# A change to a kernel

A Trainium2 kernel in raw Bass for eight cores. Each change is traced through the code before it is run; then its result is given, and at the end why.

## The inputs

From the reference program:

~~~python
kernel_name = 'mk_recurrent_d2_jaxref_1024_9b3c95'
~~~

The reference program's inputs, by name, type and shape, before any split over the cores:

~~~text
L0_attn_x: float32 [8, 4096, 1024]
L0_attn_Wk: float32 [1024, 1024]
L0_attn_Wv: float32 [1024, 1024]
L0_attn_Wr: float32 [1024, 1024]
L0_attn_Wo: float32 [1024, 1024]
L0_attn_time_decay: float32 [1024]
L0_attn_time_first: float32 [1024]
L0_ffn_w_gate: int32 [3072, 1024]
L0_ffn_w_up: int32 [3072, 1024]
L0_ffn_w_down: int32 [1024, 3072]
L1_attn_guidance_trajectories: float32 [512, 1024]
L1_ffn_weight: float32 [1024, 1024]
~~~

## The kernel

This version passes the check below. Parts that the changes do not touch are left out, as marked.

~~~python
import contextlib
import numpy as np
import ml_dtypes
import concourse.bass as bass
import concourse.mybir as mybir
from concourse.bass_utils import run_bass_kernel_spmd
F32 = mybir.dt.float32
BF16 = mybir.dt.bfloat16
I32 = mybir.dt.int32
AF = mybir.ActivationFunctionType
ALU = mybir.AluOpType
AX = mybir.AxisListType.X
S, D, HID, G = 4096, 1024, 3072, 512
T = 512
NT = T // 128
NCH = S // T
DB = D // 128
HB = HID // 128
GB = G // 128
NU = 28
NR = 4
XO = 8
KVR_BANKS = (6, 7, 0, 1, 2, 3)
def _r(t, pat, **kw):
    return t.rearrange(pat, **kw)
def window_weights():
    W = 8
    def pw(s, k):
        if s - W + k < 0 or s < 1:
            return 0.0
        w = min(s, W)
        j = k - (W - w)
        return 0.1 + 0.9 * j / (w - 1) if w > 1 else 0.1
    mcat = np.zeros((128, 256), np.float64)
    mfirst = np.zeros((128, 128), np.float64)
    for s in range(128):
        for k in range(W):
            j = s - W + 1 + k
            if j >= 0:
                mcat[j, s] = pw(128 + s, k)
                mfirst[j, s] = pw(s, k)
            else:
                mcat[128 + j, 128 + s] = pw(128 + s, k)
    return mcat.astype(np.float32), mfirst.astype(np.float32)
def build_fused():
    nc = bass.Bass("TRN2", target_bir_lowering=False)
    def dram(name, shape, dt, kind="ExternalInput"):
        return nc.dram_tensor(name, shape, dt, kind=kind).ap()
    x_in = dram("x", [S, D], F32)
    w_kvr = dram("w_kvr", [8, 128, 3072], F32)
    w_gu = dram("w_gu", [12, 128, 4096], I32)
    w_o = dram("w_o", [2, 128, 4096], F32)
    w_d = dram("w_d", [6, 128, 4096], I32)
    td_c = dram("td_c", [128, DB], F32)
    tf_c = dram("tf_c", [128, DB], F32)
    guid_d = dram("guid", [G, D], F32)
    wlT_d = dram("wlT", [D, D], F32)
    ident_d = dram("ident", [128, 128], BF16)
    mcat_d = dram("mcat", [128, 256], F32)
    mfirst_d = dram("mfirst", [128, 128], F32)
    ones_d = dram("ones", [128, 128], F32)
    out_d = dram("out", [S, D], F32, "ExternalOutput")
    b_kvr = dram("b_kvr", [8, 128, 3072], BF16, "Internal")
    b_gu = dram("b_gu", [12, 128, 4096], BF16, "Internal")
    b_o = dram("b_o", [2, 128, 4096], BF16, "Internal")
    b_d = dram("b_d", [6, 128, 4096], BF16, "Internal")
    es = contextlib.ExitStack()
    sbt = lambda name, shape, dt: es.enter_context(nc.sbuf_tensor(name, shape, dt))
    ring = [sbt("ring%d" % i, [128, 4096], BF16) for i in range(NR)]
    xbuf = [sbt("xa", [128, NT, D], F32), sbt("xb", [128, NT, D], F32)]
    xn0T = sbt("xn0T", [128, DB, T], BF16)
    kc = [sbt("kc%d" % i, [128, T], BF16) for i in range(2)]
    kvs = sbt("kvs", [128, 8, T], BF16)
    trs = sbt("trs", [128, DB, T], BF16)
    zs = [sbt("zs%d" % i, [128, T], F32) for i in range(2)]
    wkv = [sbt("wkv%d" % i, [128, T], BF16) for i in range(2)]
    h_sb = sbt("h", [128, HB, T], BF16)
    sgt = [sbt("sgt%d" % i, [128, T], BF16) for i in range(2)]
    g0 = [sbt("g0_%d" % i, [128, T], BF16) for i in range(2)]
    t1 = [sbt("t1_%d" % i, [128, T], BF16) for i in range(2)]
    xnt = [sbt("xnt%d" % i, [128, D], BF16) for i in range(2)]
    xn1T = sbt("xn1T", [128, DB, XO + T], BF16)
    eT = sbt("eT", [128, DB, T], BF16)
    dif = sbt("dif", [128, 5, D], BF16)
    exps = [sbt("exp%d" % i, [128, G], BF16) for i in range(2)]
    gwT = sbt("gwT", [128, GB, 128], BF16)
# ... lines 87 to 119 left out
    rsum = sbt("rsum", [128, 2], F32)
    gn2 = sbt("gn2", [128, GB], F32)
    ginv = sbt("ginv", [128, GB], F32)
    aw = sbt("aw", [128, DB], F32)
    awsum = sbt("awsum", [128, 1], F32)
    scaleB = sbt("scaleB", [128, 1], F32)
    rscB = sbt("rscB", [128, 1], F32)
    stmp = sbt("stmp", [128, 1], F32)
    ps = es.enter_context(nc.psum_tensor("ps", [128, 8, 512], F32))
    pt = [es_bank for es_bank in (ps[:, 4, :].bitcast(BF16), ps[:, 5, :].bitcast(BF16))]
    names = ["consts", "xin00", "xin01", "xin02", "xin03", "xin10", "xin11", "xin12", "xin13",
             "cl0", "cl1", "cl2", "cl3", "ld0", "ld1", "ld2", "ld3", "wb0", "wb1", "wb2", "wb3", "st0", "st1", "stg0", "stg1",
             "x0_tp", "x1_tp", "e_tp", "k_mm", "v_mm", "r_mm", "gate_mm", "up_mm", "o_mm", "du_mm", "dn_mm",
             "den_mm", "dots_mm", "gw_mm", "num_mm", "f1_mm", "g_tp", "tot_mm",
             "apre", "k_ev", "th_ev", "x0_ev", "x1_ev", "m2_a", "w_a", "sg_a", "exp_a", "g1_a", "s_ev", "g0_a",
             "gsq_a", "abs_a", "gt_ev",
             "dpre", "bs0_d", "bn0_d", "ap0_d", "t1_d", "x1_d", "bs1_d", "bn1_d", "ap1_d", "col_d", "kv_d",
             "e_d", "dif_ev", "den_d", "mc_d", "rs_d", "mg_d", "gw_ev", "tg_d", "h_d", "scan_d", "wkv_d", "out_d",
             "gnrm_d", "asum_d", "scl_d", "wp_d", "wl_d",
             "ppre", "pstep", "r0_p", "r1_p", "mag_p", "st_p", "x2_p", "ginv_p"]
    q = {n: es.enter_context(nc.semaphore(n)) for n in names}
    xin = [[q["xin%d%d" % (b, j)] for j in range(NT)] for b in range(2)]
    cl = [q["cl%d" % i] for i in range(NR)]
    ld = [q["ld%d" % i] for i in range(NR)]
    wb = [q["wb%d" % i] for i in range(NR)]
    st = [q["st0"], q["st1"]]
    stg = [q["stg0"], q["stg1"]]
    def unit_bf(u):
        if u < 8:
            return b_kvr[u], 3072
        if u < 20:
            return b_gu[u - 8], 4096
        if u in (20, 24):
            return b_o[(u - 20) // 4], 4096
        return b_d[u - 21 if u < 24 else u - 22], 4096
    def unit_in(u):
        if u < 8:
            return w_kvr[u]
        if u < 20:
            return w_gu[u - 8]
        if u in (20, 24):
            return w_o[(u - 20) // 4]
        return w_d[u - 21 if u < 24 else u - 22]
    def wait_landed(e, c, u):
        if c == 0:
            e.wait_ge(cl[u % NR], 16 * (u // NR + 1))
        else:
            e.wait_ge(ld[u % NR], 16 * (7 * (c - 1) + u // NR + 1))
    def wait_consumed(e, n):
        c, u = n // NU, n % NU
        if u < 8:
            e.wait_ge(q["r_mm"], 8 * c + u + 1)
        elif u < 20:
            e.wait_ge(q["up_mm"], 24 * c + 2 * (u - 8) + 2)
        elif u == 20 or u == 24:
            e.wait_ge(q["o_mm"], 8 * c + u - 16)
        elif u == 23 or u == 27:
            e.wait_ge(q["dn_mm"], 8 * c + u - 19)
        else:
            e.wait_ge(q["du_mm"], 4 * c + (u - 20 if u < 24 else u - 22))
    def xtile(c, j):
        return xbuf[c % 2][:, j, :]
    def prep_src(k):
        if k < 4:
            return guid_d[k * 128:(k + 1) * 128, :]
        i = (k - 4) % 8
        return wlT_d[i * 128:(i + 1) * 128, :]
    def sp(e):
        def load_x(c, j):
            r0 = c * T + j * 128
            e.dma_start(out=xtile(c, j), in_=x_in[r0:r0 + 128, :]).then_inc(xin[c % 2][j], 16)
        def store(t):
            e.wait_ge(q["x2_p"], t + 1)
            e.dma_start(out=out_d[t * 128:(t + 1) * 128, :], in_=tg[t % 2][:]).then_inc(st[t % 2], 16)
        for j in range(NT):
            load_x(0, j)
        for dst, src in ((identb[:], ident_d), (tdc[:], td_c), (tfc[:], tf_c), (mcat[:], mcat_d),
                         (mfirst[:], mfirst_d), (onesb[:], ones_d)):
            e.dma_start(out=dst, in_=src).then_inc(q["consts"], 16)
        for j in range(NT):
            load_x(1, j)
        for u in range(NU):
            dst, cols = unit_bf(u)
            wait_landed(e, 0, u)
            e.dma_start(out=dst, in_=ring[u % NR][:, 0:cols]).then_inc(wb[u % NR], 16)
        for c in range(1, NCH):
            for u in range(NU):
                src, cols = unit_bf(u)
                if c == 1 and u < NR:
                    e.wait_ge(wb[u], 16 * 7)
                wait_consumed(e, c * NU + u - NR)
                e.dma_start(out=ring[u % NR][:, 0:cols], in_=src).then_inc(ld[u % NR], 16)
                if u in (15, 18, 21, 24):
                    i = (u - 15) // 3
                    store(4 * (c - 1) + i)
                    if c + 1 < NCH:
                        load_x(c + 1, i)
        for i in range(NT):
            store(4 * (NCH - 1) + i)
        for b in range(2):
            e.wait_ge(st[b], 16 * 16)
    def pool(e):
        steps = [0]
        def fence(ins):
            ins.then_inc(q["pstep"], 1)
            steps[0] += 1
            e.wait_ge(q["pstep"], steps[0])
        def rsqrt(dst, v, n, done):
            y, a = py_[:, 0:n], pa_[:, 0:n]
            fence(e.tensor_tensor(y, v, mhalf[:, 0:n], ALU.pow))
            fence(e.tensor_tensor(a, y, y, ALU.mult))
            fence(e.tensor_tensor(a, a, v, ALU.mult))
            fence(e.tensor_scalar(a, a, -0.5, 1.5, ALU.mult, ALU.add))
            ins = e.tensor_tensor(dst, y, a, ALU.mult)
            if done is None:
                fence(ins)
            else:
                ins.then_inc(q[done], 1)
        def cast(u):
            _, cols = unit_bf(u)
            if u >= NR:
                wait_consumed(e, u - NR)
                e.wait_ge(wb[u % NR], 16 * (u // NR))
            e.dma_start(out=ring[u % NR][:, 0:cols], in_=unit_in(u)).then_inc(cl[u % NR], 16)
        def ln0_rstd(c, j):
            e.wait_ge(q["bn0_d"], 4 * c + j + 1)
            fence(e.tensor_scalar(pv_[:, 0:1], mv0[:, j, 1:2], 1e-5, None, ALU.add))
            rsqrt(rstd0[:, j:j + 1], pv_[:, 0:1], 1, "r0_p")
        def kvr(c):
# ... lines 249 to 254 left out
            if c > 1:
                e.wait_ge(q["den_mm"], c - 1)
                e.wait_ge(q["mg_d"], 4 * (c - 1))
                e.tensor_copy(w5[:, 0:1], w5[:, NT:NT + 1])
            e.wait_ge(q["m2_a"], 4 * c)
# ... lines 260 to 269 left out
        def ug(c):
            for i in range(NT if c > 0 else 0):
                t = 4 * (c - 1) + i
                e.wait_ge(q["tg_d"], t + 1)
                e.tensor_tensor(tg[t % 2][:], tg[t % 2][:], xtile(c - 1, i), ALU.add).then_inc(q["x2_p"], 1)
        e.memset(mhalf[:], -0.5)
# ... lines 276 to 281 left out
        for u in range(NR, NU):
# ... lines 283 to 288 left out
            if u == 23:
                for j in range(NT):
                    ln0_rstd(1, j)
        for c in range(1, NCH + 1):
            kvr(c)
            ug(c)
            if c + 1 < NCH:
                for j in range(NT):
                    ln0_rstd(c + 1, j)
    def pe(e):
        def flip(bank, src, done):
            for b in range(DB):
                m = e.transpose(pt[bank][:, b * 128:(b + 1) * 128], src(b), identb[:])
            m.then_inc(q[done], 1)
        def x0_flip(c, j):
            e.wait_ge(q["ap0_d"], 4 * c + j + 1)
            if j >= 2:
                e.wait_ge(q["x0_ev"], 4 * c + j - 1)
            elif c == 1:
                e.wait_ge(q["scl_d"], 3)
                e.wait_ge(q["gt_ev"], 4)
            elif c > 1:
                e.wait_ge(q["gw_ev"], 4 * (c - 2) + j + 3)
            flip(j % 2, lambda b: xnt[j % 2][:, b * 128:(b + 1) * 128], "x0_tp")
        def x1_flip(c, j):
            e.wait_ge(q["ap1_d"], 4 * c + j + 1)
            if j >= 2:
                e.wait_ge(q["x1_ev"], 4 * c + j - 1)
            elif c + 1 < NCH:
                e.wait_ge(q["x0_ev"], 4 * (c + 1) + j + 3)
            else:
                e.wait_ge(q["gw_ev"], 4 * (c - 1) + j + 3)
            flip(j % 2, lambda b: xnt[j % 2][:, b * 128:(b + 1) * 128], "x1_tp")
        def e_flip(c, j):
            e.wait_ge(q["e_d"], 4 * c + j + 1)
            if j >= 2:
                e.wait_ge(q["dif_ev"], 4 * c + j - 1)
            else:
                e.wait_ge(q["x1_ev"], 4 * c + j + 3)
            flip(j % 2, lambda b: eT[:, b, j * 128:(j + 1) * 128], "e_tp")
        def den(c):
            e.wait_ge(q["w_a"], c + 1)
            e.wait_ge(q["dif_ev"], 4 * c + 4)
            o = ps[:, 5, 0:NT]
            if c == 0:
                e.matmul(o[:, 0:1], mfirst[:], w5[:, 1:2], start=True, stop=True)
                e.matmul(o[:, 1:NT], mcat[:, 0:128], w5[:, 2:NT + 1], start=True, stop=False)
                m = e.matmul(o[:, 1:NT], mcat[:, 128:256], w5[:, 1:NT], start=False, stop=True)
            else:
                e.matmul(o, mcat[:, 0:128], w5[:, 1:NT + 1], start=True, stop=False)
                m = e.matmul(o, mcat[:, 128:256], w5[:, 0:NT], start=False, stop=True)
            m.then_inc(q["den_mm"], 1)
        def dots(c, i):
            if i == 0:
                e.wait_ge(q["dif_ev"], 4 * c + 4)
            elif i == 1:
                e.wait_ge(q["den_d"], 2 * c + 1)
            else:
                e.wait_ge(q["gw_ev"], 4 * c + i - 1)
            for b in range(DB):
                m = e.matmul(ps[:, 4 + i % 2, :], eT[:, b, i * 128:(i + 1) * 128], guid_nT[:, b, :],
                             start=(b == 0), stop=(b == DB - 1))
            m.then_inc(q["dots_mm"], 1)
        def f1(c, i, bank):
            t = 4 * c + i
            if bank == 6:
                if i > 0:
                    e.wait_ge(q["tg_d"], t)
                else:
                    e.wait_ge(q["k_ev"], 8 * (c + 1) + 7)
                    e.wait_ge(q["kv_d"], 8 * (c + 1) + 7)
            elif i >= 2:
                e.wait_ge(q["g1_a"], t - 1)
            if c == 0 and i == 0:
                e.wait_ge(q["wl_d"], 8)
            e.wait_ge(q["x1_ev"], t + 1)
            for b in range(DB):
                for h2 in range(2):
                    m = e.matmul(ps[:, bank + h2, :], xn1T[:, b, XO + i * 128:XO + (i + 1) * 128],
                                 wl_tern[:, b, h2 * 512:(h2 + 1) * 512], start=(b == 0), stop=(b == DB - 1))
            m.then_inc(q["f1_mm"], 1)
        def gws(c, i):
            t = 4 * c + i
            e.wait_ge(q["mg_d"], t + 1)
            for gi in range(GB):
                o = ps[:, 4 + i % 2, gi * 128:(gi + 1) * 128]
                m = e.matmul(o, exps[t % 2][:, gi * 128:(gi + 1) * 128], mg[t % 2][:, 0:128],
                             start=True, stop=(t == 0))
                if t > 0:
                    m = e.matmul(o, exps[1 - t % 2][:, gi * 128:(gi + 1) * 128],
                                 mg[1 - t % 2][:, 128:256], start=False, stop=True)
            m.then_inc(q["gw_mm"], 1)
        def num(c, i, own):
            t = 4 * c + i
            if own:
                if i > 0:
                    e.wait_ge(q["tg_d"], t)
                else:
                    e.wait_ge(q["s_ev"], 8 * (c + 1))
            else:
                e.wait_ge(q["g1_a"], t + 1)
            e.wait_ge(q["mc_d"], t + 1)
            for h2 in range(2):
                e.matmul(ps[:, 6 + h2, :], mc[t % 2][:, 0:128], dif[:, t % 5, h2 * 512:(h2 + 1) * 512],
                         start=True, stop=False)
            if t > 0:
                for h2 in range(2):
                    e.matmul(ps[0:32, 6 + h2, :], mc[1 - t % 2][:, 128:160],
                             dif[:, (t - 1) % 5, h2 * 512:(h2 + 1) * 512], start=False, stop=False)
            e.wait_ge(q["gw_ev"], t + 1)
            for gi in range(GB):
                for h2 in range(2):
                    m = e.matmul(ps[:, 6 + h2, :], gwT[:, gi, :], guidb[:, gi, h2 * 512:(h2 + 1) * 512],
                                 start=False, stop=(gi == GB - 1))
            m.then_inc(q["num_mm"], 1)
        def kvr(c):
            if c == NCH:
                for j in range(NT):
                    x1_flip(c - 1, j)
                f1(c - 1, 0, 0)
                for j in range(NT):
                    e_flip(c - 1, j)
                f1(c - 1, 1, 2)
                return
            e.wait_ge(q["x0_ev"], 4 * c + 4)
            for eb in range(DB):
                wait_landed(e, c, eb)
                wv = ring[eb % NR][:, 0:3072].rearrange("p (k i e) -> p k i e", k=3, i=DB)
                for k, done, evicted in ((0, "k_mm", "k_ev"), (1, "v_mm", "kv_d"), (2, "r_mm", "th_ev")):
                    n = 3 * eb + k
                    if n >= 6:
                        e.wait_ge(q[evicted], 8 * c + eb - 1)
                    elif c > 0 and n < 2:
                        e.wait_ge(q["s_ev"], 8 * c - 1 + n)
                    elif c > 0:
                        e.wait_ge(q["g0_a"], 8 * (c - 1) + 4 + n - 1)
                    for i in range(DB):
                        m = e.matmul(ps[:, KVR_BANKS[n % 6], :], wv[:, k, i, :], xn0T[:, i, :],
                                     start=(i == 0), stop=(i == DB - 1))
                    m.then_inc(q[done], 1)
                if c > 0:
                    if eb < 2:
                        x1_flip(c - 1, 2 * eb)
                        x1_flip(c - 1, 2 * eb + 1)
                    elif eb < 4:
                        e_flip(c - 1, 2 * eb - 4)
                        e_flip(c - 1, 2 * eb - 3)
        def ug(c):
            if c == NCH:
                L = c - 1
                den(L)
                dots(L, 0)
                dots(L, 1)
                gws(L, 0)
                num(L, 0, True)
                f1(L, 2, 0)
                dots(L, 2)
                gws(L, 1)
                num(L, 1, True)
# ... lines 448 to 454 left out
            for hb in range(HB):
# ... lines 456 to 458 left out
                wv = ring[u % NR][:].rearrange("p (b k i e) -> p b k i e", b=2, k=2, i=DB)
                for k, done, evicted in ((0, "gate_mm", "sg_a"), (1, "up_mm", "h_d")):
                    if hb >= 2:
                        e.wait_ge(q[evicted], 24 * c + hb - 1)
                    elif hb == 0 and k == 0:
                        e.wait_ge(q["th_ev"], 8 * c + 7)
                    elif hb == 0:
# ... lines 466 to 499 left out
        def od(c):
            for h2 in range(2):
                u = 20 + 4 * h2
                wait_landed(e, c, u)
                if h2 == 0:
                    e.wait_ge(q["out_d"], 8 * c + 8)
                wv = ring[u % NR][:].rearrange("p (i e) -> p i e", i=DB)
                for j in range(NT):
# ... lines 508 to 510 left out
                    elif c > 0:
                        e.wait_ge(q["tg_d"], 4 * c)
                    else:
                        e.wait_ge(q["kv_d"], 7)
                        e.wait_ge(q["k_ev"], 7)
                    for i in range(DB):
                        m = e.matmul(ps[:, 6 + j % 2, :], trs[:, i, j * 128:(j + 1) * 128], wv[:, i, :],
                                     start=(i == 0), stop=(i == DB - 1))
                    m.then_inc(q["o_mm"], 1)
                if h2 == 0:
                    e.wait_ge(q["h_d"], 24 * c + 24)
                elif c + 1 < NCH:
                    x0_flip(c + 1, 3)
                for v in range(3):
# ... lines 525 to 527 left out
                    for j in range(NT):
                        if v == 0 and h2 == 1:
                            e.wait_ge(q["g0_a"], 8 * c + j + 1)
                        for b in range(8):
                            m = e.matmul(ps[:, j, :], h_sb[:, 8 * v + b, j * 128:(j + 1) * 128], wv[:, b, :],
                                         start=(v == 0 and b == 0), stop=(v == 2 and b == 7))
                        if v == 2:
                            m.then_inc(q["dn_mm"], 1)
                        elif j == NT - 1:
                            m.then_inc(q["du_mm"], 1)
                    if h2 == 0 and c + 1 < NCH:
                        x0_flip(c + 1, v)
        e.wait_ge(q["consts"], 96)
        for j in range(NT):
            x0_flip(0, j)
        for c in range(NCH + 1):
            kvr(c)
            ug(c)
            if c < NCH:
                od(c)
    def dve(e):
        def ln0_stats(c, j):
            e.wait_ge(xin[c % 2][j], 16 * (c // 2 + 1))
            e.bn_stats(bst0[:, j, 0:6], xtile(c, j)[:, 0:512])
            e.bn_stats(bst0[:, j, 6:12], xtile(c, j)[:, 512:1024]).then_inc(q["bs0_d"], 1)
            e.wait_ge(q["bs0_d"], 4 * c + j + 1)
            e.bn_aggr(mv0[:, j, :], bst0[:, j, :]).then_inc(q["bn0_d"], 1)
        def ln0_apply(c, j):
            if j >= 2:
                e.wait_ge(q["x0_tp"], 4 * c + j - 1)
            elif c == 1:
                e.wait_ge(q["g_tp"], 4)
            elif c > 1:
                e.wait_ge(q["x1_tp"], 4 * (c - 2) + j + 3)
            e.wait_ge(q["r0_p"], 4 * c + j + 1)
            e.tensor_scalar(xnt[j % 2][:], xtile(c, j), mv0[:, j, 0:1], rstd0[:, j:j + 1],
                            ALU.subtract, ALU.mult).then_inc(q["ap0_d"], 1)
        def residual(c, h2, j):
            n = 8 * c + 4 * h2 + j
            half = slice(h2 * 512, (h2 + 1) * 512)
            e.wait_ge(q["g0_a"], n + 1)
            e.wait_ge(q["s_ev"], n + 1)
            e.tensor_tensor(t1[j % 2][:], kvs[:, 4 * h2 + j, :], g0[j % 2][:], ALU.mult).then_inc(q["t1_d"], 1)
            e.wait_ge(q["t1_d"], n + 1)
            e.tensor_tensor(xtile(c, j)[:, half], xtile(c, j)[:, half], t1[j % 2][:], ALU.add
                            ).then_inc(q["x1_d"], 1)
            e.wait_ge(q["x1_d"], n + 1)
            e.bn_stats(bst1[:, j, 6 * h2:6 * h2 + 6], xtile(c, j)[:, half]).then_inc(q["bs1_d"], 1)
            if h2 == 1:
                e.wait_ge(q["bs1_d"], n + 1)
                e.bn_aggr(mv1[:, j, :], bst1[:, j, :]).then_inc(q["bn1_d"], 1)
        def ln1_apply(c, j):
            if j >= 2:
                e.wait_ge(q["x1_tp"], 4 * c + j - 1)
            elif c + 1 < NCH:
                e.wait_ge(q["x0_tp"], 4 * (c + 1) + j + 3)
            e.wait_ge(q["r1_p"], 4 * c + j + 1)
            e.tensor_scalar(xnt[j % 2][:], xtile(c, j), mv1[:, j, 0:1], rstd1[:, j:j + 1],
                            ALU.subtract, ALU.mult).then_inc(q["ap1_d"], 1)
        def diffs(c, j):
            e.wait_ge(q["x1_ev"], 4 * c + j + 1)
            a = XO + j * 128
            e.tensor_tensor(eT[:, :, j * 128:(j + 1) * 128], xn1T[:, :, a:a + 128], xn1T[:, :, a - 1:a + 127],
                            ALU.subtract).then_inc(q["e_d"], 1)
        def dif_evict(c, j):
            t = 4 * c + j
            e.wait_ge(q["e_tp"], t + 1)
            e.tensor_copy(dif[:, t % 5, :], pt[j % 2]).then_inc(q["dif_ev"], 1)
        def kv(c, eb):
            e.wait_ge(q["k_ev"], 8 * c + eb + 1)
            e.wait_ge(q["v_mm"], 8 * c + eb + 1)
            e.tensor_tensor(kvs[:, eb, :], ps[:, KVR_BANKS[(3 * eb + 1) % 6], :], kc[eb % 2][:], ALU.mult
                            ).then_inc(q["kv_d"], 1)
        def recur(c, eb):
            n = 8 * c + eb
            z = zs[eb % 2]
            e.wait_ge(q["kv_d"], n + 1)
            e.tensor_tensor_scan(z[:], dec[:, eb:eb + 1].broadcast_to([128, T]), kvs[:, eb, :],
                                 zcarry[:, eb:eb + 1], ALU.mult, ALU.add).then_inc(q["scan_d"], 1)
            e.wait_ge(q["scan_d"], n + 1)
            e.scalar_tensor_tensor(wkv[eb % 2][:, 0:1], kvs[:, eb, 0:1], eu[:, eb:eb + 1], zcarry[:, eb:eb + 1],
                                   ALU.mult, ALU.add)
            e.scalar_tensor_tensor(wkv[eb % 2][:, 1:T], kvs[:, eb, 1:T], eu[:, eb:eb + 1], z[:, 0:T - 1],
                                   ALU.mult, ALU.add).then_inc(q["wkv_d"], 1)
            e.wait_ge(q["wkv_d"], n + 1)
            e.tensor_copy(zcarry[:, eb:eb + 1], z[:, T - 1:T])
            e.wait_ge(q["th_ev"], n + 1)
            e.scalar_tensor_tensor(trs[:, eb, :], trs[:, eb, :], 1.0, wkv[eb % 2][:], ALU.add, ALU.mult
                                   ).then_inc(q["out_d"], 1)
        def window_matrix(c, i):
            t = 4 * c + i
            e.wait_ge(q["st_p"], c + 1)
            if t >= 2:
                e.wait_ge(q["num_mm"], t)
            if t == 0:
                e.tensor_scalar(mc[0][:, 128:160], mcat[:, 128:160], c1s[:, 0:1], None, ALU.mult)
                e.tensor_scalar(mc[0][:, 0:128], mfirst[:], c1s[:, 0:1], None, ALU.mult).then_inc(q["mc_d"], 1)
            else:
                e.tensor_scalar(mc[t % 2][:], mcat[:, 0:160], c1s[:, i:i + 1], None, ALU.mult).then_inc(q["mc_d"], 1)
        def softmax_matrix(c, i):
            t = 4 * c + i
            e.wait_ge(q["exp_a"], t + 1)
            e.reciprocal(rsum[:, t % 2:t % 2 + 1], sume[:, t % 2:t % 2 + 1]).then_inc(q["rs_d"], 1)
            e.wait_ge(q["rs_d"], t + 1)
            if t >= 2:
                e.wait_ge(q["gw_mm"], t)
            r, c2 = rsum[:, t % 2:t % 2 + 1], c2s[:, i:i + 1]
            if t == 0:
                e.tensor_scalar(mg[0][:, 128:256], mcat[:, 128:256], r, c2, ALU.mult, ALU.mult)
                e.tensor_scalar(mg[0][:, 0:128], mfirst[:], r, c2, ALU.mult, ALU.mult).then_inc(q["mg_d"], 1)
            else:
                e.tensor_scalar(mg[t % 2][:], mcat[:], r, c2, ALU.mult, ALU.mult).then_inc(q["mg_d"], 1)
        def gw_evict(c, i):
            t = 4 * c + i
            e.wait_ge(q["gw_mm"], t + 1)
            if t > 0:
                e.wait_ge(q["num_mm"], t)
            e.tensor_copy(gwT[:], ps[:, 4 + i % 2, :].rearrange("p (g t) -> p g t", g=GB)).then_inc(q["gw_ev"], 1)
        def window_sum(c):
            e.wait_ge(q["den_mm"], c + 1)
            e.tensor_scalar_max(rden[:], ps[:, 5, 0:NT], 1e-8).then_inc(q["den_d"], 1)
            e.wait_ge(q["den_d"], 2 * c + 1)
            e.reciprocal(rden[:], rden[:]).then_inc(q["den_d"], 1)
        def trajectory(c, i):
            t = 4 * c + i
            e.wait_ge(q["num_mm"], t + 1)
            e.wait_ge(q["g1_a"], t + 1)
            e.wait_ge(q["den_d"], 2 * c + 2)
            if t >= 2:
                e.wait_ge(st[t % 2], 16 * (t // 2))
            e.scalar_tensor_tensor(tg[t % 2][:], _r(ps[:, 6:8, :], "p a b -> p (a b)"), rden[:, i:i + 1], g1[:],
                                   ALU.mult, ALU.mult).then_inc(q["tg_d"], 1)
        def kvr(c):
            if c > 0:
                L = c - 1
                if L > 0:
                    e.tensor_copy(xn1T[:, :, XO - 1:XO], xn1T[:, :, XO + T - 1:XO + T]).then_inc(q["col_d"], 1)
                for j in range(3):
                    residual(L, 1, j)
                ln1_apply(L, 0)
                residual(L, 1, 3)
                ln1_apply(L, 1)
            if c == NCH:
                ln1_apply(L, 2)
                ln1_apply(L, 3)
                for j in range(NT):
                    diffs(L, j)
                for j in range(NT):
                    dif_evict(L, j)
                return
            if c == 0:
                for eb in range(DB):
                    kv(c, eb)
                return
            kv(c, 0)
            ln1_apply(L, 2)
            ln1_apply(L, 3)
            diffs(L, 0)
            diffs(L, 1)
            kv(c, 1)
            diffs(L, 2)
            diffs(L, 3)
            kv(c, 2)
            dif_evict(L, 0)
            dif_evict(L, 1)
            kv(c, 3)
            dif_evict(L, 2)
            dif_evict(L, 3)
            for eb in range(4, DB):
                kv(c, eb)
        def ug(c):
            L = c - 1
            if c == NCH:
                window_matrix(L, 0)
                window_sum(L)
                for i in range(NT):
                    softmax_matrix(L, i)
                    gw_evict(L, i)
                    if i + 1 < NT:
                        window_matrix(L, i + 1)
                    trajectory(L, i)
                return
            for hb in range(HB):
                n = 24 * c + hb
                e.wait_ge(q["sg_a"], n + 1)
                e.wait_ge(q["up_mm"], n + 1)
                e.tensor_tensor(h_sb[:, hb, :], ps[:, (2 * hb + 1) % 4, :], sgt[hb % 2][:], ALU.mult
                                ).then_inc(q["h_d"], 1)
                if hb % 2 == 0 and hb < 16:
                    recur(c, hb // 2)
                if c > 0:
                    i, at = hb // 6, hb % 6
                    if hb == 0:
                        window_sum(L)
                    if at == 0:
                        window_matrix(L, i)
                    elif at == 1:
                        softmax_matrix(L, i)
                    elif at == 3:
                        gw_evict(L, i)
                    elif at == 4:
                        trajectory(L, i)
                else:
                    prep(hb)
        def prep(hb):
            if 1 <= hb < 5:
# ... lines 734 to 739 left out
                else:
                    e.wait_ge(q["x0_tp"], gi + 3)
                e.tensor_scalar(xnt[gi % 2][:], tg[gi % 2][:], ginv[:, gi:gi + 1], None, ALU.mult
                                ).then_inc(q["gnrm_d"], 1)
# ... lines 744 to 754 left out
            elif 14 <= hb < 22:
# ... lines 756 to 759 left out
                e.tensor_scalar(wl_tern[:, i, :], w, rscB[:, 0:1], 0.5, ALU.mult, ALU.is_gt)
                e.tensor_scalar(dif[:, i % 2, :], w, rscB[:, 0:1], -0.5, ALU.mult, ALU.is_lt).then_inc(q["wp_d"], 1)
                e.wait_ge(q["wp_d"], i + 1)
                e.tensor_tensor(wl_tern[:, i, :], wl_tern[:, i, :], dif[:, i % 2, :], ALU.subtract).then_inc(q["wl_d"], 1)
        def od(c):
            if c + 1 < NCH:
# ... lines 766 to 773 left out
            residual(c, 0, 1)
            if c + 1 < NCH:
                ln0_apply(c + 1, 3)
            residual(c, 0, 2)
# ... lines 778 to 786 left out
        e.wait_ge(q["consts"], 96)
        for c in range(NCH + 1):
            kvr(c)
            ug(c)
            if c < NCH:
                od(c)
    def act(e):
        def x0_evict(c, j):
            e.wait_ge(q["x0_tp"], 4 * c + j + 1)
            e.copy(xn0T[:, :, j * 128:(j + 1) * 128], _r(pt[j % 2], "p (i t) -> p i t", i=DB)
                   ).then_inc(q["x0_ev"], 1)
        def x1_evict(c, j):
            e.wait_ge(q["x1_tp"], 4 * c + j + 1)
            if j == 3 and c > 0:
                e.wait_ge(q["col_d"], c)
            a = XO + j * 128
            e.copy(xn1T[:, :, a:a + 128], _r(pt[j % 2], "p (i t) -> p i t", i=DB)).then_inc(q["x1_ev"], 1)
        def square(c, j):
            t = 4 * c + j
            e.wait_ge(q["dif_ev"], t + 1)
            if j == 0 and c > 0:
                e.wait_ge(q["st_p"], c)
                e.wait_ge(q["tg_d"], 4 * c)
            if t > 0:
                e.wait_ge(q["m2_a"], t)
            e.activation(g1[:], dif[:, t % 5, :], AF.Square, accum_out=m2[:, j:j + 1]).then_inc(q["m2_a"], 1)
        def weights(c):
            e.wait_ge(q["mag_p"], c + 1)
            e.activation(w5[:, 1:NT + 1], mag[:], AF.Tanh, scale=2.0).then_inc(q["w_a"], 1)
        def softmax_exp(c, i):
            t = 4 * c + i
            e.wait_ge(q["dots_mm"], t + 1)
            e.wait_ge(q["st_p"], c + 1)
            if t >= 2:
                e.wait_ge(q["gw_mm"], t)
                e.wait_ge(q["rs_d"], t - 1)
            e.activation(exps[t % 2][:], ps[:, 4 + i % 2, :], AF.Exp, scale=esc[:, i:i + 1],
                         accum_out=sume[:, t % 2:t % 2 + 1]).then_inc(q["exp_a"], 1)
        def gate1(c, i, bank):
            t = 4 * c + i
            e.wait_ge(q["f1_mm"], t + 1)
            if i > 0:
                e.wait_ge(q["tg_d"], t)
            else:
                e.wait_ge(q["m2_a"], 4 * c + 4)
            e.activation(g1[:], _r(ps[:, bank:bank + 2, :], "p a b -> p (a b)"), AF.Silu, scale=scaleB[:, 0:1]
                         ).then_inc(q["g1_a"], 1)
        def down_gate(c, h2, j):
            n = 8 * c + 4 * h2 + j
            e.wait_ge(q["dn_mm"], n + 1)
            if n >= 2:
                e.wait_ge(q["t1_d"], n - 1)
            e.activation(g0[j % 2][:], ps[:, j, :], AF.Silu, scale=1.0 / 16129.0).then_inc(q["g0_a"], 1)
        def attn_evict(c, h2, j):
            n = 8 * c + 4 * h2 + j
            e.wait_ge(q["o_mm"], n + 1)
            e.activation(kvs[:, 4 * h2 + j, :], ps[:, 6 + j % 2, :], AF.Copy, scale=0.5).then_inc(q["s_ev"], 1)
        def kvr(c):
            L = c - 1
            if c == NCH:
                for j in range(NT):
                    x1_evict(L, j)
                for j in range(NT):
                    square(L, j)
                weights(L)
                return
            for eb in range(DB):
                n = 8 * c + eb
                e.wait_ge(q["k_mm"], n + 1)
                if n >= 2:
                    e.wait_ge(q["kv_d"], n - 1)
                e.copy(kc[eb % 2][:], ps[:, KVR_BANKS[3 * eb % 6], :]).then_inc(q["k_ev"], 1)
                e.wait_ge(q["r_mm"], n + 1)
                if eb == 0 and c > 0:
                    e.wait_ge(q["o_mm"], 8 * c)
                e.activation(trs[:, eb, :], ps[:, KVR_BANKS[(3 * eb + 2) % 6], :], AF.Tanh, scale=0.5
                             ).then_inc(q["th_ev"], 1)
                if c > 0:
                    if eb < 2:
                        x1_evict(L, 2 * eb)
                        x1_evict(L, 2 * eb + 1)
                    elif 3 <= eb < 5:
                        square(L, 2 * eb - 6)
                        square(L, 2 * eb - 5)
                    elif eb == 6:
                        weights(L)
        def ug(c):
            L = c - 1
            if c == NCH:
                gate1(L, 0, 0)
                softmax_exp(L, 0)
                softmax_exp(L, 1)
                gate1(L, 1, 2)
                softmax_exp(L, 2)
                gate1(L, 2, 0)
                softmax_exp(L, 3)
                gate1(L, 3, 2)
                return
            for hb in range(HB):
                n = 24 * c + hb
                if c > 0:
                    if hb % 6 == 1:
                        softmax_exp(L, hb // 6)
                    elif hb % 6 == 2:
                        gate1(L, hb // 6, 6)
                else:
                    prep(hb)
                e.wait_ge(q["gate_mm"], n + 1)
                if n >= 2:
                    e.wait_ge(q["h_d"], n - 1)
                e.activation(sgt[hb % 2][:], ps[:, 2 * hb % 4, :], AF.Silu, scale=1.0 / 127.0
                             ).then_inc(q["sg_a"], 1)
# ... lines 899 to 965 left out
    def blocks(w, dt):
        w = np.asarray(w, dt)
        o, i = w.shape
        return w.reshape(o // 128, 128, i // 128, 128).transpose(0, 3, 2, 1)
    def halves(w, dt):
        w = np.asarray(w, dt)
        o, i = w.shape
        return w.reshape(2, o // 2, i // 128, 128).transpose(0, 3, 2, 1)
# ... lines 974 to 990 left out
_NC_CACHE = {}
def kernel(**inputs):
    x = np.asarray(inputs["L0_attn_x"], np.float32)
    B = x.shape[0]
# ... lines 995 to 1006 left out
~~~

## The check

Each version is built for the chip and then run in the instruction-level simulator with its race detector on. The run must end, and the outputs must be finite and agree with the reference within bounds. A version can fail by a data race, a semaphore race, a deadlock, NaN or inf, wrong values, a read of memory that it has not written, or a refusal by the build. The simulator fills memory that was never written with NaN and refuses most reads of bytes that still belong to an earlier tile.

## Change 1, to the kernel above

~~~diff
--- before.py
+++ after.py
@@ -64,6 +64,7 @@
     b_gu = dram("b_gu", [12, 128, 4096], BF16, "Internal")
     b_o = dram("b_o", [2, 128, 4096], BF16, "Internal")
     b_d = dram("b_d", [6, 128, 4096], BF16, "Internal")
+    row_d = dram("row", [1, D], BF16, "Internal")
     es = contextlib.ExitStack()
     sbt = lambda name, shape, dt: es.enter_context(nc.sbuf_tensor(name, shape, dt))
     ring = [sbt("ring%d" % i, [128, 4096], BF16) for i in range(NR)]
@@ -129,12 +130,12 @@
     pt = [es_bank for es_bank in (ps[:, 4, :].bitcast(BF16), ps[:, 5, :].bitcast(BF16))]
     names = ["consts", "xin00", "xin01", "xin02", "xin03", "xin10", "xin11", "xin12", "xin13",
              "cl0", "cl1", "cl2", "cl3", "ld0", "ld1", "ld2", "ld3", "wb0", "wb1", "wb2", "wb3", "st0", "st1", "stg0", "stg1",
-             "x0_tp", "x1_tp", "e_tp", "k_mm", "v_mm", "r_mm", "gate_mm", "up_mm", "o_mm", "du_mm", "dn_mm",
+             "x0_tp", "x1_tp", "sh0", "sh1", "cr0", "cr1", "row", "k_mm", "v_mm", "r_mm", "gate_mm", "up_mm", "o_mm", "du_mm", "dn_mm",
              "den_mm", "dots_mm", "gw_mm", "num_mm", "f1_mm", "g_tp", "tot_mm",
              "apre", "k_ev", "th_ev", "x0_ev", "x1_ev", "m2_a", "w_a", "sg_a", "exp_a", "g1_a", "s_ev", "g0_a",
              "gsq_a", "abs_a", "gt_ev",
              "dpre", "bs0_d", "bn0_d", "ap0_d", "t1_d", "x1_d", "bs1_d", "bn1_d", "ap1_d", "col_d", "kv_d",
-             "e_d", "dif_ev", "den_d", "mc_d", "rs_d", "mg_d", "gw_ev", "tg_d", "h_d", "scan_d", "wkv_d", "out_d",
+             "row0_d", "e_d", "dif_d", "den_d", "mc_d", "rs_d", "mg_d", "gw_ev", "tg_d", "h_d", "scan_d", "wkv_d", "out_d",
              "gnrm_d", "asum_d", "scl_d", "wp_d", "wl_d",
              "ppre", "pstep", "r0_p", "r1_p", "mag_p", "st_p", "x2_p", "ginv_p"]
     q = {n: es.enter_context(nc.semaphore(n)) for n in names}
@@ -143,6 +144,8 @@
     ld = [q["ld%d" % i] for i in range(NR)]
     wb = [q["wb%d" % i] for i in range(NR)]
     st = [q["st0"], q["st1"]]
+    sh = [q["sh0"], q["sh1"]]
+    cr = [q["cr0"], q["cr1"]]
     stg = [q["stg0"], q["stg1"]]
     def unit_bf(u):
         if u < 8:
@@ -188,6 +191,23 @@
         def load_x(c, j):
             r0 = c * T + j * 128
             e.dma_start(out=xtile(c, j), in_=x_in[r0:r0 + 128, :]).then_inc(xin[c % 2][j], 16)
+        def shift(c, j):
+            t = 4 * c + j
+            if t >= 5:
+                e.wait_ge(q["num_mm"], t - 3)
+            if j == 0 and c > 0:
+                e.wait_ge(cr[1], 16 * 2 * c)
+                e.dma_start(out=dif[0:1, t % 5, :], in_=row_d).then_inc(q["row"], 16)
+            e.wait_ge(q["ap1_d"], t + 1)
+            e.dma_start(out=dif[1:128, t % 5, :], in_=xnt[j % 2][0:127, :]).then_inc(sh[j % 2], 16)
+            if j < 3:
+                if t >= 4:
+                    e.wait_ge(q["num_mm"], t - 2)
+                e.dma_start(out=dif[0:1, (t + 1) % 5, :], in_=xnt[j % 2][127:128, :]).then_inc(cr[j % 2], 16)
+            elif c + 1 < NCH:
+                if c > 0:
+                    e.wait_ge(q["row"], 16 * c)
+                e.dma_start(out=row_d, in_=xnt[j % 2][127:128, :]).then_inc(cr[j % 2], 16)
         def store(t):
             e.wait_ge(q["x2_p"], t + 1)
             e.dma_start(out=out_d[t * 128:(t + 1) * 128, :], in_=tg[t % 2][:]).then_inc(st[t % 2], 16)
@@ -209,11 +229,16 @@
                     e.wait_ge(wb[u], 16 * 7)
                 wait_consumed(e, c * NU + u - NR)
                 e.dma_start(out=ring[u % NR][:, 0:cols], in_=src).then_inc(ld[u % NR], 16)
+                if u in (3, 4):
+                    shift(c - 1, 2 * u - 6)
+                    shift(c - 1, 2 * u - 5)
                 if u in (15, 18, 21, 24):
                     i = (u - 15) // 3
                     store(4 * (c - 1) + i)
                     if c + 1 < NCH:
                         load_x(c + 1, i)
+        for j in range(NT):
+            shift(NCH - 1, j)
         for i in range(NT):
             store(4 * (NCH - 1) + i)
         for b in range(2):
@@ -319,16 +344,9 @@
             else:
                 e.wait_ge(q["gw_ev"], 4 * (c - 1) + j + 3)
             flip(j % 2, lambda b: xnt[j % 2][:, b * 128:(b + 1) * 128], "x1_tp")
-        def e_flip(c, j):
-            e.wait_ge(q["e_d"], 4 * c + j + 1)
-            if j >= 2:
-                e.wait_ge(q["dif_ev"], 4 * c + j - 1)
-            else:
-                e.wait_ge(q["x1_ev"], 4 * c + j + 3)
-            flip(j % 2, lambda b: eT[:, b, j * 128:(j + 1) * 128], "e_tp")
         def den(c):
             e.wait_ge(q["w_a"], c + 1)
-            e.wait_ge(q["dif_ev"], 4 * c + 4)
+            e.wait_ge(q["x1_ev"], 4 * c + 4)
             o = ps[:, 5, 0:NT]
             if c == 0:
                 e.matmul(o[:, 0:1], mfirst[:], w5[:, 1:2], start=True, stop=True)
@@ -340,7 +358,8 @@
             m.then_inc(q["den_mm"], 1)
         def dots(c, i):
             if i == 0:
-                e.wait_ge(q["dif_ev"], 4 * c + 4)
+                e.wait_ge(q["x1_ev"], 4 * c + 4)
+                e.wait_ge(q["e_d"], 4 * c + 4)
             elif i == 1:
                 e.wait_ge(q["den_d"], 2 * c + 1)
             else:
@@ -406,8 +425,6 @@
                 for j in range(NT):
                     x1_flip(c - 1, j)
                 f1(c - 1, 0, 0)
-                for j in range(NT):
-                    e_flip(c - 1, j)
                 f1(c - 1, 1, 2)
                 return
             e.wait_ge(q["x0_ev"], 4 * c + 4)
@@ -427,12 +444,11 @@
                                      start=(i == 0), stop=(i == DB - 1))
                     m.then_inc(q[done], 1)
                 if c > 0:
-                    if eb < 2:
-                        x1_flip(c - 1, 2 * eb)
-                        x1_flip(c - 1, 2 * eb + 1)
-                    elif eb < 4:
-                        e_flip(c - 1, 2 * eb - 4)
-                        e_flip(c - 1, 2 * eb - 3)
+                    if eb == 0:
+                        x1_flip(c - 1, 0)
+                        x1_flip(c - 1, 1)
+                    elif eb < 3:
+                        x1_flip(c - 1, eb + 1)
         def ug(c):
             if c == NCH:
                 L = c - 1
@@ -559,6 +575,7 @@
                 e.wait_ge(q["g_tp"], 4)
             elif c > 1:
                 e.wait_ge(q["x1_tp"], 4 * (c - 2) + j + 3)
+                e.wait_ge(cr[j], 16 * 2 * (c - 1))
             e.wait_ge(q["r0_p"], 4 * c + j + 1)
             e.tensor_scalar(xnt[j % 2][:], xtile(c, j), mv0[:, j, 0:1], rstd0[:, j:j + 1],
                             ALU.subtract, ALU.mult).then_inc(q["ap0_d"], 1)
@@ -579,6 +596,8 @@
         def ln1_apply(c, j):
             if j >= 2:
                 e.wait_ge(q["x1_tp"], 4 * c + j - 1)
+                e.wait_ge(q["dif_d"], 4 * c + j - 1)
+                e.wait_ge(cr[j % 2], 16 * (2 * c + 1))
             elif c + 1 < NCH:
                 e.wait_ge(q["x0_tp"], 4 * (c + 1) + j + 3)
             e.wait_ge(q["r1_p"], 4 * c + j + 1)
@@ -589,10 +608,16 @@
             a = XO + j * 128
             e.tensor_tensor(eT[:, :, j * 128:(j + 1) * 128], xn1T[:, :, a:a + 128], xn1T[:, :, a - 1:a + 127],
                             ALU.subtract).then_inc(q["e_d"], 1)
-        def dif_evict(c, j):
+        def token_diffs(c, j):
             t = 4 * c + j
-            e.wait_ge(q["e_tp"], t + 1)
-            e.tensor_copy(dif[:, t % 5, :], pt[j % 2]).then_inc(q["dif_ev"], 1)
+            e.wait_ge(sh[j % 2], 16 * (2 * c + j // 2 + 1))
+            if j > 0:
+                e.wait_ge(cr[(j - 1) % 2], 16 * (2 * c + (j - 1) // 2 + 1))
+            elif c > 0:
+                e.wait_ge(q["row"], 16 * c)
+            else:
+                e.wait_ge(q["row0_d"], 1)
+            e.tensor_tensor(dif[:, t % 5, :], xnt[j % 2][:], dif[:, t % 5, :], ALU.subtract).then_inc(q["dif_d"], 1)
         def kv(c, eb):
             e.wait_ge(q["k_ev"], 8 * c + eb + 1)
             e.wait_ge(q["v_mm"], 8 * c + eb + 1)
@@ -662,37 +687,41 @@
                 L = c - 1
                 if L > 0:
                     e.tensor_copy(xn1T[:, :, XO - 1:XO], xn1T[:, :, XO + T - 1:XO + T]).then_inc(q["col_d"], 1)
+                else:
+                    e.memset(dif[0:1, 0, :], 0.0).then_inc(q["row0_d"], 1)
                 for j in range(3):
                     residual(L, 1, j)
                 ln1_apply(L, 0)
                 residual(L, 1, 3)
                 ln1_apply(L, 1)
             if c == NCH:
+                token_diffs(L, 0)
                 ln1_apply(L, 2)
+                token_diffs(L, 1)
                 ln1_apply(L, 3)
+                token_diffs(L, 2)
+                token_diffs(L, 3)
                 for j in range(NT):
                     diffs(L, j)
-                for j in range(NT):
-                    dif_evict(L, j)
                 return
             if c == 0:
                 for eb in range(DB):
                     kv(c, eb)
                 return
             kv(c, 0)
+            token_diffs(L, 0)
             ln1_apply(L, 2)
+            token_diffs(L, 1)
             ln1_apply(L, 3)
+            kv(c, 1)
             diffs(L, 0)
             diffs(L, 1)
-            kv(c, 1)
+            kv(c, 2)
+            token_diffs(L, 2)
+            token_diffs(L, 3)
             diffs(L, 2)
+            kv(c, 3)
             diffs(L, 3)
-            kv(c, 2)
-            dif_evict(L, 0)
-            dif_evict(L, 1)
-            kv(c, 3)
-            dif_evict(L, 2)
-            dif_evict(L, 3)
             for eb in range(4, DB):
                 kv(c, eb)
         def ug(c):
@@ -803,7 +832,7 @@
             e.copy(xn1T[:, :, a:a + 128], _r(pt[j % 2], "p (i t) -> p i t", i=DB)).then_inc(q["x1_ev"], 1)
         def square(c, j):
             t = 4 * c + j
-            e.wait_ge(q["dif_ev"], t + 1)
+            e.wait_ge(q["dif_d"], t + 1)
             if j == 0 and c > 0:
                 e.wait_ge(q["st_p"], c)
                 e.wait_ge(q["tg_d"], 4 * c)
@@ -862,9 +891,11 @@
                 e.activation(trs[:, eb, :], ps[:, KVR_BANKS[(3 * eb + 2) % 6], :], AF.Tanh, scale=0.5
                              ).then_inc(q["th_ev"], 1)
                 if c > 0:
-                    if eb < 2:
-                        x1_evict(L, 2 * eb)
-                        x1_evict(L, 2 * eb + 1)
+                    if eb == 0:
+                        x1_evict(L, 0)
+                        x1_evict(L, 1)
+                    elif eb < 3:
+                        x1_evict(L, eb + 1)
                     elif 3 <= eb < 5:
                         square(L, 2 * eb - 6)
                         square(L, 2 * eb - 5)
~~~

### Trace

1. Hunks in order.
 - DRAM `row_d` [1, D] bf16 is added. Semaphores `e_tp`, `dif_ev` go; `sh0/1`, `cr0/1`, `row`, `row0_d`, `dif_d` come.
 - SP: `shift(c, j)` copies `xnt[j%2]` down one partition into `dif[:, t%5]`, row 127 into row 0 of the next slot, or through `row_d` for j=3. Calls stand at u=3, 4 of the loop and after it.
 - PE: `e_flip` is removed; `den` and `dots(0)` wait `x1_ev`, `e_d`; the flips move to eb 0, 1, 2.
 - DVE: `ln0_apply` and `ln1_apply` get `cr`/`dif_d` waits; `token_diffs` replaces `dif_evict`; a memset fills row 0; `kvr` is reordered.
 - ACT: `square` waits `dif_d`; `x1_evict` moves to eb 0, 1, 2.

2. Values and operands. The old path subtracted bf16 transposes, then transposed the result; the new one subtracts the same bf16 numbers untransposed. Row 0 of token 0 is zero by `e.memset(dif[0:1, 0, :], 0.0)`. `token_diffs` has two SBUF inputs that both start at partition 0. The DMAs are [127, 1024] and [1, 1024] with dim 0 as partition. All legal, and the result has the same meaning.

3. Is every row of a slot written before `token_diffs` reads it? Rows 1..127: `sh[j%2]` at 16*(2c + j//2 + 1); for c=0, j=2 this is 32, two shifts on `sh0`. Row 0: j=1 waits cr0 at 16*(2c+1), j=2 waits cr1 at 16*(2c+1), j=3 waits cr0 at 16*(2c+2). For j=0, c>0 `row` reaches 16*c, with one row DMA per chunk from c=1. Counts agree.

4. Can two increments on one semaphore be in flight together? shift(c,2) needs `ap1_d` of j=2, which follows `cr[0]` ≥ 16*(2c+1) and `dif_d` (hence `sh0`). For cr1 the j=3 carry of chunk c and the j=1 carry of c+1 are separated by SP's `e.wait_ge(cr[1], 16 * 2 * c)` in shift(c+1,0). `row_d` is rewritten only after `e.wait_ge(q["row"], 16 * c)`. No such overlap.

5. Slots of `dif`. Tile t overwrites t-5, whose last reader is num(t-4): `num_mm` ≥ t-3 covers it. The carry into (t+1)%5 overwrites t-4, read last by num(t-3): `num_mm` ≥ t-2 covers it. At t=5: num_mm 2; its carry: 3. The prep scratch in slots 0 and 1 is finished earlier on DVE, and the DMAs follow `ap1_d`. PE's `num` still follows the writes, since `den` waits `w_a`, which follows the mags, the squares and `dif_d`.

6. Deadlock, c=1. At u=3, SP has issued units 0..3 and waits `ap1_d` 1 and 2; DVE produces these before kv(1,0) and from units already loaded. kv(1,0), token_diffs(0,0), ln1_apply(0,2), token_diffs(0,1), ln1_apply(0,3) need only shifts 0, 1 and PE's flips 0, 1, issued after eb=0. PE then runs eb=1, flip 2, eb=2, flip 3. eb=3 waits `kv_d` 8c+2, from kv(c,1), which follows ln1_apply(L,3). SP's load at u=4 needs only `r_mm` 8c+1. ACT meets x1_evict 2 at eb=1 and 3 at eb=2, then squares at eb=3 and 4, with token_diffs before kv(c,3). No cycle. For c=8, the shifts follow the ring loop, which waits for no chunk-7 dif.

7. PSUM. Banks 4 and 5 lose `e_flip`. den writes bank 5 after `x1_ev` 4c+4, the eviction of flip 3; dots 0 writes bank 4 under the same wait; dots 1 waits `den_d`. The removed `dif_ev` waits protected reads that no longer exist. eT reaches dots through `e_d` 4c+4.

8. Reuse of `xnt` by ln0. ln0_apply(c, j) for c>1, j<2 overwrites what ln1 of chunk c-2 left in j=2, 3. The readers outside DVE are flips (`x1_tp`), shift DMAs (`sh`, waited by token_diffs) and carries (`cr[j]` ≥ 16*2*(c-1), both carries of every chunk up to c-2). At c=2: 32; at c=7: 192, carries through chunk 5. Closed by the added line for chunks 0 to 5.

9. Reuse of `xnt` by ln1 in one chunk: j=2 waits cr0 at 16*(2c+1) and j=3 waits cr1 at the same value, plus `dif_d`. Closed.

10. What frees `xnt` for chunk 7? ln1 of chunk 6 is applied in kvr(7), after ln0 of chunk 7 in od(6). There is no chunk 8, so od(7) runs no ln0_apply, and ln1_apply(7, 0) and ln1_apply(7, 1) are the next writers. Their branch `elif c + 1 < NCH` is false, so they wait only `r1_p`.
 - xnt[0]: the carry of (6,2) brings cr0 to 16*14 = 224, and token_diffs(6,3) waited exactly 16*(12+1+1) = 224. Safe.
 - xnt[1]: the carry of (6,3) is `e.dma_start(out=row_d, in_=xnt[j % 2][127:128, :])`, bringing cr1 to 224. DVE's largest cr1 wait by then is 16*13 = 208, in token_diffs(6,2) and ln1_apply(6,3).

11. Does another engine carry that order to DVE? Only SP waits cr1 ≥ 224, in shift(7,0), after the whole ring loop. What follows it is the row DMA and the shift whose `ap1_d` 29 wait ln1_apply(7,0) feeds. DVE first learns of it in token_diffs(7,0) through `row` 112, and ln1_apply(7,1) comes before that in kvr(8). Pool, PE and ACT never wait cr.

12. Could the later ring loads on SP's queue give the order? They are issued after the row DMA and PE waits for them. The Trainium skill's DMA page says completion is not FIFO per issuing engine and names the completion semaphore as the order an author has. A semaphore write is strongly ordered after earlier writes of one SDMA engine, so the real timing gap, a whole chunk, would hide the hazard. By semaphores, though, the read of xnt[1] row 127 and the write by ln1_apply(7,1) stay unordered.

13. Left-out parts: parts of kvr of pool, of ug of PE, and of prep and od, are not printed; the hunks add no cr wait there.

14. Weighing. Values, counts, slots and progress hold. The one open pair is the chunk-6 carry to `row_d` against ln1_apply(7,1) on xnt[1]; the guard the change put in `ln0_apply` has no counterpart for the last chunk. It does not depend on the schedule as an ordering fact, though a detector that treats one queue as ordered would miss it. The forecast is a data race reported there.

Verdict before the run: it fails with a data race (chance of passing: 36 in 100).

### Result

The version passed the check. It also gave the right result on a Trainium2 chip.

## Why change 1 passed

A near version failed with a semaphore race:

~~~text
SemaphoreRace: The program ends on core 0 but no engine of the core is ordered after these semaphore increments. Wait for each on core 0 before the program ends (a plain Pool drain also waits for Pool's own DMAs):
  semaphore $130 cr1: SP (I-756) (incremented it to 256)
~~~

From that version to this one:

~~~diff
--- before.py
+++ after.py
@@ -205,5 +205,5 @@
                     e.wait_ge(q["num_mm"], t - 2)
                 e.dma_start(out=dif[0:1, (t + 1) % 5, :], in_=xnt[j % 2][127:128, :]).then_inc(cr[j % 2], 16)
-            else:
+            elif c + 1 < NCH:
                 if c > 0:
                     e.wait_ge(q["row"], 16 * c)
~~~

The place that broke in the near version is the end of the program. With a bare `else:`, the chunk-7 carry ran its `row_d` DMA and raised cr1 to 256. The message says no engine is ordered after that increment, and the printed waits agree: the largest cr1 wait is 240, in `token_diffs` for (7,2), 16*(14+0+1). The rule comes from the message: for a DMA's increment such as this one, some engine of the core must be ordered after it before the program ends, here by a wait.

`elif c + 1 < NCH:` drops that DMA, whose row no later chunk would read. cr1 then ends at 240. cr0 ends at 256, which `token_diffs` (7,3) waits for; both sh semaphores end at 256 and `row` at 112, also waited for.

The chunk-6 carry out of xnt[1] is ordered before `ln1_apply(7, 1)` by later work. SP issues it at u=4, then the 128-partition loads, u=5 first. The Trainium skill's DMA page says such a load uses all 16 engines, and that when a later descriptor of one queue and engine completes, an earlier one has finished reading. PE waits for that load and raises `v_mm`; `kv(7, 5)` on DVE waits for `v_mm` 62, before `ln1_apply(7, 1)`. That this is how the checker orders the pair is likely; no message shows it.

The trace in hindsight. Steps 11, 12 and 14 went wrong. Step 11 says "DVE first learns of it in token_diffs(7,0) through `row` 112", although the ring load, PE and `kv(7, 5)` reach DVE earlier. Step 12 found this path and rejected it on "completion is not FIFO per issuing engine". That warning concerns a later DMA on few engines against an earlier one on many. Here the later load covers all 16, and the hazard is only the carry's read of xnt[1], which the page guarantees finished. Step 14's claim that the pair is open on every schedule falls with it, and the passing version has no such fault.

No step compared each semaphore's last value with its largest wait. Doing so over `shift` and `token_diffs` would have given 240 against 240 for cr1 and shown why `elif c + 1 < NCH:` is there.

To carry over. When a change adds DMA semaphores to a chunk loop, compare each one's final count with the largest wait on it, the last chunk above all. Before calling a DMA's read of a buffer unordered with a later write, check whether a later awaited DMA on the same queue covers all of its engines.
